# A change to a kernel

A Trainium2 kernel in raw Bass. Each change is traced through the code before it is run; then its result is given, and at the end why.

## The inputs

From the reference program:

~~~python
kernel_name = 'mk_flamingo_gated_d1_seqx_r4_0a0707'
~~~

The reference program's inputs, by name, type and shape:

~~~text
x: float32 [4, 1024, 256]
ctx_768: float32 [4, 154, 192]
mask_BxS2_bk0: bool [4, 154]
g_xattn: float32 [1]
g_ffn: float32 [1]
L0_xattn_W_q: float32 [256, 512]
L0_xattn_W_k: float32 [192, 512]
L0_xattn_W_v: float32 [192, 512]
L0_xattn_W_o: float32 [512, 256]
L0_xattn_b_o: float32 [256]
L0_ffn_gate_w: float32 [32, 256]
L0_ffn_e_bias: float32 [32]
L0_ffn_up_w: float32 [32, 128, 256]
L0_ffn_down_w: float32 [32, 256, 128]
L0_ffn_shared_up_w: float32 [512, 256]
L0_ffn_shared_down_w: float32 [256, 512]
~~~

## The kernel

This version passes the check below. Parts that the changes do not touch are left out, as marked.

~~~python
from contextlib import ExitStack
import concourse.bass as bass
from concourse import mybir
F32 = mybir.dt.float32
BF16 = mybir.dt.bfloat16
I32 = mybir.dt.int32
U32 = mybir.dt.uint32
U8 = mybir.dt.uint8
ALU = mybir.AluOpType
ACT = mybir.ActivationFunctionType
AX_X = mybir.AxisListType.X
P = 128
EPS = 1e-5
BIG = 3.0e38
RSQRT_MAGIC = 1597463007.0
ROUTED_SCALE = 2.5
N_TOK, D = 4096, 256
NB, J = 4, 154
NH, DH, INNER = 8, 64, 512
KC, MC = D // P, INNER // P
NE, NG, GE, TOPG, TOPK = 32, 8, 4, 4, 6
NT = N_TOK // P
TB = 4
NBLK = NT // TB
JP = 160
NCH = NH * JP // P
N_WIN = 8
BANK_H = (3, 2, 3)
BANK_0 = (0, 3, 5)
HALVES = ((0, 4), (1, 5), (2, 6), (3, 7))
REGION = N_TOK + P
N_TILES = 224
N_PAIRS = N_TILES // 2
DUMMY = NE * REGION
WIN = P + J + P
V_SIZE = N_WIN * P
V_AT = NT * D
K_AT = V_AT + NB * V_SIZE
PROB_AT = K_AT + MC * NB * J
Q_AT = PROB_AT + NCH * P
ATT_AT = Q_AT + MC * P
TAIL = NE * 512
RING_BANKS = (0, 1, 2, 3, 4, 5, 7)
FIRST_Q = 11
HEAD_ORDER = ((0, 0), (1, 1), (0, 1), (1, 2), (2, 2), (3, 3), (2, 3), (3, 4), (4, 5), (5, 6), (4, 6), (5, 7), (6, 7),
              (7, 8), (6, 8), (7, 9))
C_EYE, C_IOTA, C_BASE, C_TRI, C_CUM, C_TILE, C_EXP, C_SEG, C_PAD, C_DST = 0, 128, 160, 192, 320, 448, 672, 673, 674, 675
C_ALL = C_DST + TB * TOPK
PAUSE = 320
R_ID, R_W, R_TO, R_BASE, ROW = D, D + TOPK, D + 2 * TOPK, D + 3 * TOPK, D + 3 * TOPK + 2
GAP = 5
DVE_NORM = tuple(t for t in range(10, NT) if t % 4 in (2, 3))
ROW_0 = DUMMY - TOPK * N_TOK
SEG_END = (4, 8, 12, 16, 20, 24, 28, 30, 31, NT)
NSEG = len(SEG_END)
NTAB = -(-NSEG // 4)
TABLES = [(4 * a, min(4, NSEG - 4 * a) * NE) for a in range(NTAB)]
DONE = [-(-((TOPK * P * t + NE * (P - 1)) // P) // 2) for t in SEG_END[:-1]]
PART_LOAD = {DONE[g] + 4 + 3 * i: 4 * g + i for g in range(6) for i in range(4)}
PART_LOAD.update({DONE[6] + 4 + 2 * i: 24 + i for i in range(4)})
STORED = sum(p + 13 < N_PAIRS for p in PART_LOAD)
N_EARLY, N_LAST = len(PART_LOAD), NT - SEG_END[6]
SHARED_STEP = {2 + 5 * i: i for i in range(8 * (NBLK - GAP) - TB)}
def flamingo_block(nc, x, ctx_t, mask, g_xattn, g_ffn, w_q, w_k, w_v, w_o, b_o, gate_t, e_bias,
                   w_sh, w_moe, consts, out):
    x_tiles = x.rearrange("(t p) d -> p t d", p=P)
    out_tiles = out.rearrange("(t p) d -> t p d", p=P)
    rows = nc.dram_tensor("routed_rows", [DUMMY + NE * P + P, ROW], F32, kind="Internal").ap()
    parts = nc.dram_tensor("token_parts", [TOPK * N_TOK + N_TILES * P, D], F32, kind="Internal").ap()
    part_tiles = parts[0:TOPK * N_TOK, :].rearrange("(t p k) d -> t p (k d)", p=P, k=TOPK)
    with ExitStack() as ctx:
        def sb(name, shape, dt):
            return ctx.enter_context(nc.sbuf_tensor(name, shape, dt))
        def sem(name):
            return ctx.enter_context(nc.semaphore(name))
        ps = ctx.enter_context(nc.psum_tensor("ps", [P, 8, 512], F32))
# ... lines 77 to 88 left out
        cst = sb("cst", [P, C_ALL], F32)
# ... lines 90 to 114 left out
        h_late = hid[:, 1, :, :]
        h_odd = big[:, TAIL:TAIL + 4 * TB * P].rearrange("p (s n) -> p s n", s=4)
        h_shared = [h_late, h_odd] * 3 + [h_late, h_late]
        x_n2b = big[:, TAIL + 4 * TB * P:TAIL + 4 * TB * P + TB * ROW].rearrange("p (t d) -> p t d", t=TB)
        hid_0 = hid[:, 0, :, :].rearrange("p s n -> p (s n)")
        att = sb("att", [P, 3 * NCH * P], F32)
        prob = [att[:, 0:NCH * P], att[:, NCH * P:2 * NCH * P], big[:, PROB_AT:Q_AT]]
        x_n2c = att[:, 0:TB * ROW].rearrange("p (t d) -> p t d", t=TB)
        prob_t = att[:, 2 * NCH * P:3 * NCH * P]
        xt = att[:, 0:1024].rearrange("p (r n) -> p r n", r=2)
        h_t = att[:, 1616:2128].rearrange("p (r n) -> p r n", r=2)
        w_up = [att[:, i:i + 512].rearrange("p (j n) -> p j n", j=2) for i in (1104, 2128)]
        x2t = [a.rearrange("p (c n) -> p c n", c=KC) for a in (
            hid_0[:, 0:1024], hid_0[:, 1024:2048], mid[:, 0:1024], mid[:, 1024:2048], mid[:, 2048:3072],
            mid[:, 12 * ROW:12 * ROW + 1024], mid[:, 12 * ROW + 1024:12 * ROW + 2048], att[:, 2816:3840])]
        sums = big[:, 0:N_LAST * TOPK * D].rearrange("p (r k d) -> p r k d", r=N_LAST, k=TOPK)
        parts_sb = [a.rearrange("p (k d) -> p k d", k=TOPK) for a in (
            big[:, TAIL:TAIL + TOPK * D], big[:, TAIL + TOPK * D:TAIL + 2 * TOPK * D],
            x_n2[:, :, :].rearrange("p t d -> p (t d)")[:, 0:TOPK * D])]
# ... lines 134 to 157 left out
        run = sb("run", [P, (NSEG + 1) * NE], BF16)
        live = run[:, NSEG * NE:(NSEG + 1) * NE]
# ... lines 160 to 171 left out
        tiles_i = x_n1[:, 0, 0:4 * NTAB].bitcast(I32)
# ... lines 173 to 240 left out
        s_sca = [sem(f"rows_scattered_{i}") for i in range(3)]
# ... lines 242 to 247 left out
        s_row = sem("tile_table_ready")
        s_zf = sem("padding_cleared")
        s_ld = [sem(f"rows_loaded_{i}") for i in range(6)]
        s_xtp = sem("rows_t_psum")
        s_xts = sem("rows_t")
        s_eup = sem("expert_hidden_psum")
        s_ewu = sem("expert_up_weights_copied")
# ... lines 255 to 257 left out
        s_pick = sem("row_weights_ready")
        s_ys = [sem(f"expert_out_scattered_{i}") for i in range(8)]
        s_pl = [sem(f"parts_loaded_{i}") for i in range(3)]
        s_pl2 = [sem(f"late_parts_loaded_{i}") for i in range(N_LAST)]
        s_pp = sem("parts_psum")
        s_pause = sem("scatter_paused")
        s_fin = sem("tile_finished")
        s_st = sem("output_stored")
        norm_sets = [x_n2[:, 0:TB, :], x_n2[:, TB:2 * TB, :], x_n2b, x_n2c]
        def normed_blk(b):
            return norm_sets[b % 3 if b < NBLK - 1 else 3]
        def normed(t):
            return normed_blk(t // TB)[:, t % TB, :]
        block = ctx.enter_context(nc.Block())
        def map_groups():
            for b in range(0, NB, 2):
                for m in range(MC):
                    yield "k", b // 2, m
                for i in range(2):
                    for n in range(2):
                        yield "v", b + i, n
        groups = list(map_groups())
        def saved(eng, g):
            return (g + 2) // 2 if eng == 0 else (g + 1) // 2
        @block.sync
        def _(sp):
# ... lines 284 to 291 left out
            sp.dma_start(rows[DUMMY:DUMMY + NE * P, :].rearrange("(t p) d -> p t d", p=P),
                         pad_row[:].unsqueeze(1).broadcast_to([P, NE, ROW])).then_inc(s_zf, 16)
            sp.wait_ge(s_xb, NT)
            for i in range(2):
                sp.wait_ge(s_xn1, NT // 2 * (i + 1))
                sp.dma_start(w_exp[:, 8 * i:8 * i + 8, :], w_moe[:, 8 * i:8 * i + 8, :]).then_inc(s_we[i], 16)
            sp.wait_ge(s_av, NT)
            sp.dma_start(w_exp[:, 16:NE, :], w_moe[:, 16:NE, :]).then_inc(s_we[2], 16)
            sp.wait_ge(s_end, 1)
            regs = [[sp.alloc_register(f"sp_row_{i}_{j}") for j in range(4)] for i in range(4)]
            for q in range(NE // 4):
                sp.load(regs[q % 4], end_i[0:1, 4 * q:4 * q + 4])
                for j in range(4):
                    at = sp.snap(regs[q % 4][j], min_val=0, max_val=DUMMY)
                    sp.dma_start(rows[bass.ds(at, P), :], pad_row[:]).then_inc(s_zf, 16)
            for i in range(3):
                sp.wait_ge(s_sca[i], 16 * 24 * len(range(i, NBLK, 3)))
            sp.wait_ge(s_zf, 16 * (NE + 1))
            sp.wait_ge(s_row, 1)
            sp.wait_ge(s_up, 4 * 5)
            def load_rows(p):
                if p % 2 == 0:
                    sp.load(regs[p // 2 % 4], row_i[0:1, 2 * p:2 * p + 4])
                if p >= 6:
                    sp.wait_ge(s_xtp, p - 5)
                    sp.wait_ge(s_pick, (p - 6) // 2 + 1)
                for j in range(2):
                    at = sp.snap(regs[p // 2 % 4][p % 2 * 2 + j], min_val=0, max_val=DUMMY + NE * P)
                    sp.dma_start(ring[:, p % 6, j, :], rows[bass.ds(at, P), :]).then_inc(s_ld[p % 6], 16)
            def store(t):
                sp.wait_ge(s_fin, t + 1)
                sp.dma_start(out_tiles[t], x_all[:, t, :]).then_inc(s_st, 16)
            for p in range(N_PAIRS):
                load_rows(p)
                if p - 13 in PART_LOAD:
                    store(PART_LOAD[p - 13])
            sp.wait_ge(s_edn, N_PAIRS)
            for i in range(N_LAST):
                t = NT - N_LAST + i
                if t in SEG_END:
                    done = DONE[SEG_END.index(t) + 1] if t < SEG_END[-2] else N_PAIRS
                    for j in range(8):
                        sp.wait_ge(s_ys[j], 32 * -(-(done - j) // 8))
                sp.dma_start(sums[:, i, :, :].rearrange("p k d -> p (k d)"), part_tiles[NT - N_LAST + i]).then_inc(s_pl2[i], 16)
            for t in range(STORED, NT - N_LAST):
# ... lines 337 to 339 left out
        def _(pool):
# ... lines 341 to 353 left out
            def add_bias(t):
                if t % 8 == 0:
                    pool.wait_ge(s_x[t // 8], 16)
                nc.gpsimd.tensor_tensor(x_all[:, t, :], x_in[:, t, :], bias_o[:], ALU.add).then_inc(s_xb, 1)
# ... lines 358 to 360 left out
            def normalise(T):
                pool.wait_ge(s_rs, T + 1)
                p3 = prob[T % 3].rearrange("p (h j) -> p h j", h=NH)[:, :, 0:J]
                nc.gpsimd.tensor_tensor(p3, p3, rsum[:, T % 2, :].unsqueeze(2).broadcast_to([P, NH, J]),
                                        ALU.mult).then_inc(s_pn, 1)
            paused = [0]
            def pause():
                if paused[0]:
                    pool.wait_ge(s_pause, paused[0])
                else:
                    pool.wait_ge(s_xb, NT)
                paused[0] += 1
                nc.gpsimd.memset(bias_o[:].bitcast(BF16)[:, 0:PAUSE], 0.0).then_inc(s_pause, 1)
            def scatter(i):
                t, k = i // TOPK, i % TOPK
                if t % TB == 0 and k == 0:
                    pool.wait_ge(s_slot, t // TB + 1)
                nc.gpsimd.indirect_dma_start(
                    rows, bass.IndirectOffsetOnAxis(ap=slots[:, t, k:k + 1], axis=0), normed(t), None
                ).then_inc(s_sca[t // TB % 3], 16)
                pause()
            sent = 0
# ... lines 383 to 395 left out
            for p in range(N_PAIRS):
                pool.wait_ge(s_ey[p % 2], p // 2 + 1)
                for j in range(2):
                    nc.gpsimd.indirect_dma_start(
                        parts, bass.IndirectOffsetOnAxis(ap=place[:, p // 2 % 8, p % 2 * 2 + j:p % 2 * 2 + j + 1], axis=0),
                        y_sb[p % 8][:, j * D:(j + 1) * D], None,
                        bounds_check=bound, oob_is_err=False).then_inc(s_ys[p % 8], 16)
                    pause()
        @block.scalar
        def _(act):
            A = nc.scalar
# ... lines 407 to 411 left out
            act.dma_start(gates[:, 1:2], g_ffn.partition_broadcast(P)).then_inc(s_const, 16)
            act.dma_start(cst[:], consts).then_inc(s_const, 16)
            act.dma_start(bias_o[:], b_o.partition_broadcast(P)).then_inc(s_const, 16)
            act.dma_start(bias_e[:], e_bias.partition_broadcast(P)).then_inc(s_const, 16)
# ... lines 416 to 420 left out
            def save_x1t(T):
                act.wait_ge(s_hx, T + 1)
                A.activation(x1t[:, :, :].rearrange("p c n -> p (c n)"), ps[:, 6, 0:256], ACT.Copy).then_inc(s_x1t, 1)
            def save_q(T):
                act.wait_ge(s_qp, T + 1)
                A.activation(q_t[:, :, :].rearrange("p m n -> p (m n)"), ps[:, 6, :], ACT.Copy).then_inc(s_q, 1)
            for g, (kind, b, n) in enumerate(groups):
                if g % 2:
# ... lines 429 to 435 left out
                if g == 8:
                    act.wait_ge(s_wq, 32)
                    A.activation(wo, wo, ACT.Copy, scale=tanh_g[:, 0:1]).then_inc(s_wos, 1)
                if kind == "k":
                    A.activation(k_all[:, n, 2 * b * J:2 * (b + 1) * J], ps[:, bank, 0:2 * J], ACT.Copy,
                                 scale=DH ** -0.5).then_inc(s_ma, 1)
                else:
                    A.activation(v_all[b][:, 512 * n:512 * n + 512], ps[:, bank, :], ACT.Copy).then_inc(s_ma, 1)
            def exps(T, q):
                act.wait_ge(s_max, 3 * T + q + 1)
                if q == 0 and T >= 3:
                    act.wait_ge(s_ptp, 2 * T - 4)
                for i in range(BANK_H[q]):
                    h = BANK_0[q] + i
                    ins = A.activation(prob[T % 3][:, h * JP:h * JP + J], ps[:, q, i * J:(i + 1) * J], ACT.Exp,
                                       bias=nmax[:, T % 2, h:h + 1], accum_out=esum[:, T % 2, h:h + 1])
                ins.then_inc(s_exp, 1)
            def save_prob_t(T, g):
                if g <= 1:
                    act.wait_ge(s_ptp, 2 * T + g + 1)
                if g == 0 and T >= 1:
                    act.wait_ge(s_hx, T + 4)
                n = 256 if g == 2 else 512
                A.activation(prob_t[:, 512 * g:512 * g + n], ps[:, 3 + g % 2, 0:n], ACT.Copy).then_inc(s_pt, 1)
            def save_heads(T):
                act.wait_ge(s_hx, T + 5)
                A.activation(att_t, ps[:, 7, :], ACT.Copy).then_inc(s_at, 1)
            def hidden(i, s):
                act.wait_ge(s_up, 4 * i + s + 1)
                if s == 0 and i >= 2:
                    act.wait_ge(s_dn, 2 * (i - 1))
                h = h_shared[i][:, s, :]
                A.activation(h, ps[:, s, :], ACT.Relu).then_inc(s_relu, 1)
                act.drain()
                A.activation(h, h, ACT.Square).then_inc(s_h, 1)
            def hidden_late(i, s):
                act.wait_ge(s_up, 4 * i + s + 1)
                if s == 0 and i == GAP:
                    act.wait_ge(s_dn, 2 * GAP)
                if s == 0 and i > GAP:
                    act.wait_ge(s_dn2, 4 * (i - GAP))
                h = h_late[:, s, :]
                A.activation(h, ps[:, 4, :], ACT.Relu).then_inc(s_relu, 1)
                act.drain()
                A.activation(h, h, ACT.Square).then_inc(s_h, 1)
            def save_x2t(b, j):
                act.wait_ge(s_x2p, b + 1)
                if b == NBLK - 1:
                    act.wait_ge(s_av, NT)
                A.activation(x2t[b][:, :, 256 * j:256 * j + 256].rearrange("p c (t n) -> p c t n", t=2),
                             ps[:, 5 - j, :].rearrange("p (t c n) -> p c t n", t=2, c=KC), ACT.Copy).then_inc(s_x2t, 1)
            def logits_exp(b):
                act.wait_ge(s_lg, b + 1)
                if b >= 1:
                    act.wait_ge(s_lt, b)
                A.activation(exp_t[:], ps[:, 5, 0:P], ACT.Exp, scale=-1.0).then_inc(s_le, 1)
# ... lines 492 to 516 left out
                    hidden(i, s)
            save_x2t(7, 0)
            save_x2t(7, 1)
            logits_exp(7)
            for i in range(2, GAP):
                for s in range(4):
                    hidden(i, s)
            def save_rows_t(p):
                act.wait_ge(s_xtp, p + 1)
                A.activation(xt[:, p % 2, :], ps[:, p % 2, :], ACT.Copy).then_inc(s_xts, 1)
            regs = [[act.alloc_register(f"act_exp_{i}_{j}") for j in range(4)] for i in range(2)]
            def copy_up(p):
                if p == 0:
                    act.wait_ge(s_row, 1)
                    for i in range(3):
                        act.wait_ge(s_we[i], 16)
                if p % 2 == 0:
                    act.load(regs[p // 2 % 2], exp_i[0:1, 2 * p:2 * p + 4])
                for j in range(2):
                    e = act.snap(regs[p // 2 % 2][p % 2 * 2 + j], min_val=0, max_val=NE - 1)
                    ins = A.activation(w_up[p % 2][:, j, :], w_exp[:, bass.ds(e, 1), 0:256].rearrange("p a n -> p (a n)"), ACT.Copy)
                ins.then_inc(s_ewu, 1)
            def save_out(p):
                act.wait_ge(s_edn, p + 1)
                act.wait_ge(s_pick, p // 2 + 1)
                if p >= 8:
                    act.wait_ge(s_ys[p % 8], 32 * (p // 8))
                for j in range(2):
                    ins = A.activation(y_sb[p % 8][:, j * D:(j + 1) * D], ps[:, 6, j * D:(j + 1) * D], ACT.Copy,
                                       scale=pair_w[:, p // 2 % 8, j, 0:1])
                ins.then_inc(s_ey[0], 1)
            def load_parts(t):
                if t in (0, *SEG_END):
                    done = DONE[(0, *SEG_END).index(t)]
                    for i in range(8):
                        act.wait_ge(s_ys[i], 32 * -(-(done - i) // 8))
                if t == 0:
                    act.wait_ge(s_dn, 2 * GAP)
                if t >= 3:
                    act.wait_ge(s_fin, t - 2)
                act.dma_start(parts_sb[t % 3].rearrange("p k d -> p (k d)"), part_tiles[t]).then_inc(s_pl[t % 3], 16)
            for p in range(2):
                save_rows_t(p)
                copy_up(p)
            for p in range(N_PAIRS + 1):
# ... lines 562 to 566 left out
                if p in SHARED_STEP and SHARED_STEP[p] % 8 < 4:
                    hidden_late(GAP + SHARED_STEP[p] // 8, SHARED_STEP[p] % 8)
                if p in PART_LOAD:
                    load_parts(PART_LOAD[p])
            for t in range(NT - N_LAST, NT):
                act.wait_ge(s_fin, t + 1)
                act.dma_start(out_tiles[t], x_all[:, t, :]).then_inc(s_st, 16)
        @block.vector
        def _(dve):
            V = nc.vector
# ... lines 577 to 599 left out
            def stats(t):
                dve.wait_ge(s_x[t // 8], 16)
                for i in range(2):
                    V.bn_stats(st1[:, t % 4 + i, :], x_in[:, t + i, :])
                dve.drain()
                for i in range(2):
                    V.bn_aggr(mv1[:, t + i, :], st1[:, t % 4 + i, :])
            def norm_in_scale(a, b):
                dve.drain()
                n = slice(a, b)
                newton(mv1[:, n, 1], rstd1[:, n], nwt[:, 0, n], nwt[:, 1, n], nwt[:, 2, n])
            def norm_in(T):
                if T >= 2:
                    dve.wait_ge(s_hx, T - 1)
                V.tensor_scalar(x_n1[:, T % 2, :], x_in[:, T, :], mv1[:, T, 0:1], rstd1[:, T:T + 1],
                                ALU.subtract, ALU.mult).then_inc(s_xn1, 1)
# ... lines 616 to 635 left out
            def maxima(T, q):
                if q == 0:
                    dve.wait_ge(s_sc, T + 1)
                h, n = BANK_0[q], BANK_H[q]
                V.tensor_reduce(nmax[:, T % 2, h:h + n], ps[:, q, 0:n * J].rearrange("p (a j) -> p a j", a=n),
                                op=ALU.max, axis=AX_X, negate=True).then_inc(s_max, 1)
            def invert(T):
                dve.wait_ge(s_exp, 3 * T + 3)
                V.reciprocal(rsum[:, T % 2, :], esum[:, T % 2, :]).then_inc(s_rs, 1)
            def normalise(T):
                p3 = prob[T % 3].rearrange("p (h j) -> p h j", h=NH)[:, :, 0:J]
                V.tensor_tensor(p3, p3, rsum[:, T % 2, :].unsqueeze(2).broadcast_to([P, NH, J]), ALU.mult).then_inc(s_pnv, 1)
            def residual(T):
                dve.wait_ge(s_av, T + 1)
                dve.wait_ge(s_xb, T + 1)
                V.tensor_tensor(x_all[:, T, :], ps[:, 7, 0:D], x_all[:, T, :], ALU.add).then_inc(s_x1, 1)
                dve.drain()
                V.bn_stats(st2[:], x_all[:, T, :])
                dve.drain()
                V.bn_aggr(mv2[:, T % (2 * TB), :], st2[:])
            def norm_out(b):
# ... lines 657 to 695 left out
                if 3 <= b < NBLK - 1:
                    dve.wait_ge(s_x2p, b - 2)
                    dve.wait_ge(s_sca[b % 3], 16 * 24 * (b // 3))
                for i in range(TB):
                    T = TB * b + i
                    V.tensor_scalar(normed(T)[:, 0:D], x_all[:, T, :], mv[:, i, 0:1], rstd2[:, i:i + 1],
                                    ALU.subtract, ALU.mult).then_inc(s_xn2, 1)
            def add_shared(i, h):
                dve.wait_ge(s_dn, 2 * i + h + 1)
                x2 = x_all[:, TB * i + 2 * h:TB * i + 2 * h + 2, :].rearrange("p t d -> p (t d)")
                V.scalar_tensor_tensor(x2, ps[:, 6 + h, :], tanh_g[:, 1:2], x2, ALU.mult, ALU.add).then_inc(s_acc, 1)
            def add_late(t):
                dve.wait_ge(s_dn2, t - TB * GAP + 1)
                V.scalar_tensor_tensor(x_all[:, t, :], ps[:, 5, t % 2 * D:(t % 2 + 1) * D], tanh_g[:, 1:2], x_all[:, t, :],
                                       ALU.mult, ALU.add).then_inc(s_acc2, 1)
# ... lines 711 to 756 left out
            def router_slots(b):
# ... lines 758 to 760 left out
                V.tensor_reduce(run_d[:], sel[:].rearrange("p t e -> p e t"), op=ALU.add, axis=AX_X)
                if TB * b + 2 in SEG_END:
                    V.tensor_tensor(run_h[:], sel[:, 2, :], sel[:, 3, :], ALU.add)
                dve.drain()
                V.tensor_tensor(key[:], key[:], sel[:], ALU.mult)
                V.tensor_tensor(live, live, run_d[:], ALU.add)
                dve.drain()
                for i in range(TB):
                    V.max(best[:, i, :], key[:, i, :])
                dve.drain()
                V.tensor_copy(normed_blk(b)[:, :, R_ID:R_ID + TOPK], best[:, :, 0:TOPK])
                V.tensor_scalar(slots[:, TB * b:TB * b + TB, :], best[:, :, 0:TOPK], -1.0, None, ALU.add)
                if TB * b + 3 in SEG_END:
                    seg = SEG_END.index(TB * b + 3) + 1
                    V.tensor_tensor(run[:, seg * NE:(seg + 1) * NE], live, sel[:, 3, :], ALU.subtract)
                if TB * b + 2 in SEG_END:
                    seg = SEG_END.index(TB * b + 2) + 1
                    V.tensor_tensor(run[:, seg * NE:(seg + 1) * NE], live, run_h[:], ALU.subtract)
                if TB * (b + 1) in SEG_END[:-1]:
                    seg = SEG_END.index(TB * (b + 1)) + 1
                    V.tensor_copy(run[:, seg * NE:(seg + 1) * NE], live)
                V.tensor_tensor(hot[:], key[:].unsqueeze(2).broadcast_to([P, TB, TOPK, NE]),
                                best[:, :, 0:TOPK].unsqueeze(3).broadcast_to([P, TB, TOPK, NE]), ALU.is_equal)
                dve.drain()
                V.tensor_tensor(picked[:], hot[:], score[:].unsqueeze(2).broadcast_to([P, TB, TOPK, NE]), ALU.mult)
                dve.drain()
            def router_weights(b):
                r = normed_blk(b)
                w = weight[:]
                V.tensor_reduce(w, picked[:], op=ALU.add, axis=AX_X)
                V.tensor_scalar(r[:, :, R_TO:R_TO + TOPK], cst[:, C_DST:C_DST + TB * TOPK].rearrange("p (t k) -> p t k", t=TB),
                                float(TB * b * P * TOPK), None, ALU.add)
                dve.drain()
                V.tensor_reduce(total[:], w, op=ALU.add, axis=AX_X)
                dve.drain()
                V.tensor_scalar(total[:], total[:], 1e-20, None, ALU.add)
                dve.drain()
                V.reciprocal(total[:], total[:])
# ... lines 799 to 834 left out
            add_shared(0, 1)
            router_groups(7)
            router_select(7)
            router_slots(7)
            router_weights(7)
            add_shared(1, 0)
            add_shared(1, 1)
            dve.wait_ge(s_cnt, 1)
            V.scalar_tensor_tensor(end_i[:], ps[0:1, 4, 32:32 + NE], -1.0, base_e[0:1, :], ALU.add, ALU.add).then_inc(s_end, 1)
            V.tensor_scalar(tiles_i, ps[:, 4, 0:4 * NTAB], float(P - 1), None, ALU.add)
            dve.drain()
            V.tensor_scalar(tiles_i, tiles_i, 7, None, ALU.logical_shift_right)
            dve.drain()
            V.tensor_copy(tiles_c.rearrange("p s a n -> p (s a n)"), tiles_i)
            dve.drain()
            V.tensor_tensor(tiles_bf[:], tiles_c[:, 0, :, :], tiles_c[:, 1, :, :], ALU.subtract)
            V.tensor_tensor(tiles_f, tiles_c[:, 0, :, :], tiles_c[:, 1, :, :], ALU.subtract).then_inc(s_til, 1)
            V.tensor_scalar(spill, iota_t, float(P), cst[:, C_PAD:C_PAD + 1], ALU.mult, ALU.add)
            dve.drain()
            V.tensor_scalar(tile_key[:], spill, float(ROW_0 + 1 - TOPK * N_TOK), None, ALU.add)
            dve.wait_ge(s_cum, 1)
            V.tensor_copy(cum[:], ps[:, 4, 64:64 + 2 * NTAB:2])
            dve.drain()
            V.tensor_tensor(excl[:], cum[:], tiles_f[:, :, 0], ALU.subtract)
            V.tensor_tensor(skip[:], tiles_c[:, 0, :, 0], cum[:], ALU.subtract)
            dve.drain()
            for a, (_, n) in enumerate(TABLES):
                V.tensor_scalar(skip_m[0:n, a * P:(a + 1) * P], skip[0:n, a:a + 1].broadcast_to([n, P]), float(P),
                                cst[0:n, C_SEG:C_SEG + 1], ALU.mult, ALU.add)
                V.tensor_scalar(inside[0:n, a, 0:N_TILES], cst[0:n, C_TILE:C_TILE + N_TILES], excl[0:n, a:a + 1], None, ALU.is_ge)
            dve.drain()
            for a, (_, n) in enumerate(TABLES):
# ... lines 867 to 871 left out
            dve.drain()
            V.tensor_scalar(row_i[:], tile_key[0:1, :], -1.0, None, ALU.add).then_inc(s_row, 1)
            for i in range(2, GAP):
                add_shared(i, 0)
                add_shared(i, 1)
            def pick_rows(q):
                for p in (2 * q, 2 * q + 1):
                    dve.wait_ge(s_ld[p % 6], 32 * (p // 6 + 1))
                    if q >= 8:
                        dve.wait_ge(s_ys[p % 8], 32 * (p // 8 - 1))
                r = ring[:, 2 * q % 6:2 * q % 6 + 2, :, :].rearrange("p a j d -> p (a j) d")
                V.tensor_tensor(is_e[:], r[:, :, R_ID:R_ID + TOPK], tile_key[:, 4 * q:4 * q + 4].unsqueeze(2).broadcast_to([P, 4, TOPK]),
# ... lines 884 to 891 left out
                V.tensor_tensor(place[:, q % 8, :], pair_w[:, q % 8, :, 1], to_spill[:], ALU.add).then_inc(s_pick, 1)
            def relu_square(p):
                dve.wait_ge(s_eup, p + 1)
                h, r = ps[:, 2 + p % 2, 0:256], relu[p % 2]
                V.tensor_scalar(r, h, 0.0, None, ALU.max)
                dve.drain()
                V.scalar_tensor_tensor(h_t[:, p % 2, :], h, 0.0, r, ALU.max, ALU.mult).then_inc(s_eht, 1)
            def save_out(p):
                dve.wait_ge(s_edn, p + 1)
                if p >= 8:
                    dve.wait_ge(s_ys[p % 8], 32 * (p // 8))
                w = pair_w[:, p // 2 % 8, 2:4, 0]
                V.tensor_tensor(y_sb[p % 8].rearrange("p (j d) -> p j d", j=2),
                                ps[:, 7, :].rearrange("p (j d) -> p j d", j=2),
                                w.unsqueeze(2).broadcast_to([P, 2, D]), ALU.mult).then_inc(s_ey[1], 1)
            def add_parts(t, step):
                g = parts_sb[t % 3]
                if step == 0:
                    dve.wait_ge(s_pl[t % 3], 16 * (t // 3 + 1))
                    V.tensor_tensor(g[:, 0:3, :], g[:, 0:3, :], g[:, 3:6, :], ALU.add)
                elif step == 1:
                    V.tensor_tensor(g[:, 0, :], g[:, 0, :], g[:, 1, :], ALU.add)
                    V.tensor_tensor(x_all[:, t, :], x_all[:, t, :], g[:, 2, :], ALU.add)
                else:
                    V.tensor_tensor(x_all[:, t, :], x_all[:, t, :], g[:, 0, :], ALU.add).then_inc(s_fin, 1)
            pick_rows(0)
# ... lines 918 to 948 left out
        def _(pe):
            M = nc.tensor.matmul
            pe.wait_ge(s_clr, 1)
            pe.wait_ge(s_wk, 16)
            def normed_1_t(T):
                pe.wait_ge(s_xn1, T + 1)
                if T == 0:
                    pe.wait_ge(s_ready, 1)
                else:
                    pe.wait_ge(s_q, T)
                for c in range(KC):
                    ins = nc.tensor.transpose(ps[:, 6, c * P:(c + 1) * P], x_n1[:, T % 2, c * P:(c + 1) * P], ident)
                ins.then_inc(s_hx, 1)
            def queries(T):
                pe.wait_ge(s_x1t, T + 1)
                for m in range(MC):
                    for c in range(KC):
                        ins = M(ps[:, 6, m * P:(m + 1) * P], wq[:, c, m * P:(m + 1) * P], x1t[:, c, :],
                                start=c == 0, stop=c == KC - 1, skip_group_check=True)
                ins.then_inc(s_qp, 1)
# ... lines 969 to 994 left out
            normed_1_t(1)
            pe.wait_ge(s_ma, saved(0, len(groups) - 1))
            pe.wait_ge(s_mv, saved(1, len(groups) - 1))
            pe.wait_ge(s_mask, 1)
            def bank_free(T, q):
                if T >= 1:
                    pe.wait_ge(s_exp, 3 * T - 2 + q)
            def mask_row(b, q):
                r = slice(0, DH) if q == 0 else slice(DH, 2 * DH)
                return M(ps[:, q, 0:BANK_H[q] * J].rearrange("p (h j) -> p h j", j=J), ones_bf[r, :],
                         mask_bf[r, b:b + 1, :].broadcast_to([DH, BANK_H[q], J]), start=True, stop=False,
                         skip_group_check=True)
            def head(b, m, half):
                h = HALVES[m][half]
                q = 0 if h < BANK_0[1] else 1 if h < BANK_0[2] else 2
                r = slice(half * DH, (half + 1) * DH)
                at = (h - BANK_0[q]) * J
                return M(ps[:, q, at:at + J], q_t[r, m, :], k_all[r, m, b * J:(b + 1) * J], start=False, stop=True,
                         skip_group_check=True)
# ... lines 1014 to 1048 left out
            def heads_out(T):
# ... lines 1050 to 1052 left out
                for i, (h, c) in enumerate(HEAD_ORDER):
                    if i in (0, 7, 13):
                        pe.wait_ge(s_pt, 3 * T + (0, 7, 13).index(i) + 1)
                    at = (h % 4 + c % 5) * P + h // 4 * DH
                    ins = M(ps[h % 2 * DH:(h % 2 + 1) * DH, 7, h // 2 * P:(h // 2 + 1) * P], v_all[b][:, at:at + DH],
# ... lines 1058 to 1061 left out
            def attn_out(T):
                pe.wait_ge(s_at, T + 1)
                if T == 0:
                    pe.wait_ge(s_wos, 1)
                for m in range(MC):
                    ins = M(ps[:, 7, 0:D], att_t[:, m * P:(m + 1) * P], wo[:, m, :], start=m == 0, stop=m == MC - 1,
                            skip_group_check=True)
                ins.then_inc(s_av, 1)
            def normed_2_t(b, j):
# ... lines 1071 to 1075 left out
                for i in range(2):
                    T = TB * b + 2 * j + i
# ... lines 1078 to 1082 left out
            def logits(b):
                pe.wait_ge(s_x2t, 2 * b + 2)
                for c in range(KC):
                    for i in range(TB):
                        ins = M(ps[i * NE:(i + 1) * NE, 5, 0:P], gate_w[:, c, :], x2t[b][:, c, i * P:(i + 1) * P],
                                start=c == 0, stop=c == KC - 1, skip_group_check=True)
                ins.then_inc(s_lg, 1)
            def logits_t(b):
                pe.wait_ge(s_le, b + 1)
                nc.tensor.transpose(ps[:, 5, 0:P], exp_t[:], ident).then_inc(s_lt, 1)
            def ranks(b):
                pe.wait_ge(s_sel, b + 1)
                if b >= 1:
                    pe.wait_ge(s_slot, b)
                o = ps[:, 5, 0:P].rearrange("p (t e) -> p t e", t=TB)
                M(o, tri_bf[:], sel[:], start=True, stop=False, skip_group_check=True)
                M(o, ones_bf[:], live.unsqueeze(1).broadcast_to([P, TB, NE]), start=False, stop=False, skip_group_check=True)
                for i in range(TB - 1):
                    ins = M(o[:, i + 1:TB, :], ones_bf[:], sel[:, i:i + 1, :].broadcast_to([P, TB - 1 - i, NE]),
                            start=False, stop=i == TB - 2, skip_group_check=True)
                ins.then_inc(s_rk, 1)
# ... lines 1104 to 1116 left out
            def down(i, h):
                if h == 0:
                    pe.wait_ge(s_h, 4 * i + 4)
                if i == 0:
                    pe.wait_ge((s_q, s_x1)[h], NT)
                else:
                    pe.wait_ge(s_acc, 2 * i - 1 + h)
                for t in (2 * h, 2 * h + 1):
                    for s in range(4):
                        ins = M(ps[:, 6 + h, t % 2 * D:(t % 2 + 1) * D], h_shared[i][:, s, t * P:(t + 1) * P], down_sh[:, s, :],
                                start=s == 0, stop=s == 3, skip_group_check=True)
                ins.then_inc(s_dn, 1)
            def up_late(i, s):
                if s == 0:
                    pe.wait_ge(s_x2t, 2 * i + 2)
                pe.wait_ge(s_relu, 4 * i + s)
                for c in range(KC):
                    ins = M(ps[:, 4, :], up_sh[:, c, s, :], x2t[i][:, c, :], start=c == 0, stop=c == KC - 1)
                ins.then_inc(s_up, 1)
            def down_late(t):
                if t % TB == 0:
                    pe.wait_ge(s_h, t + TB)
                if t > TB * GAP:
                    pe.wait_ge(s_acc2, t - TB * GAP)
                for s in range(4):
                    ins = M(ps[:, 5, t % 2 * D:(t % 2 + 1) * D], h_late[:, s, t % TB * P:(t % TB + 1) * P], down_sh[:, s, :],
                            start=s == 0, stop=s == 3, skip_group_check=True)
                ins.then_inc(s_dn2, 1)
# ... lines 1145 to 1188 left out
            down(1, 1)
            pe.wait_ge(s_slot, NBLK)
            for a, (s, n) in enumerate(TABLES):
                for i in range(2):
                    at = 2 * (i * NTAB + a)
                    M(ps[0:n, 4, at:at + 2], run[:, (s + 1 - i) * NE:(s + 1 - i) * NE + n], ones_bf[:, 0:2], start=True, stop=True,
                      skip_group_check=True)
            M(ps[:, 4, 32:32 + NE], ones_bf[:], live, start=True, stop=True, skip_group_check=True).then_inc(s_cnt, 1)
            up(3, 0)
            up(3, 1)
# ... lines 1199 to 1225 left out
            def rows_t(p):
                pe.wait_ge(s_ld[p % 6], 32 * (p // 6 + 1))
                if p == 0:
                    pe.wait_ge(s_relu, 4 * GAP)
                for j in range(2):
                    for c in range(KC):
                        ins = nc.tensor.transpose(ps[:, p % 2, j * 256 + c * P:j * 256 + (c + 1) * P],
                                                  ring[:, p % 6, j, c * P:(c + 1) * P], ident)
                ins.then_inc(s_xtp, 1)
            def expert(p, j):
                return pe.snap(regs[p // 2 % 2][p % 2 * 2 + j], min_val=0, max_val=NE - 1)
            def expert_up(p):
                pe.wait_ge(s_xts, p + 1)
                pe.wait_ge(s_ewu, p + 1)
                for j in range(2):
                    for c in range(KC):
                        ins = M(ps[:, 2 + p % 2, j * P:(j + 1) * P], w_up[p % 2][:, j, c * P:(c + 1) * P],
                                xt[:, p % 2, j * 256 + c * P:j * 256 + (c + 1) * P],
                                start=c == 0, stop=c == KC - 1, skip_group_check=True)
                ins.then_inc(s_eup, 1)
            def expert_down(p):
                if p % 2 == 0:
                    pe.load(regs[p // 2 % 2], exp_i[0:1, 2 * p:2 * p + 4])
                pe.wait_ge(s_eht, p + 1)
                if p < 2:
                    pe.wait_ge(s_acc, 2 * GAP - 1 + p)
                elif p % 2 == 0:
                    pe.wait_ge(s_ey[0], p // 2)
                for j in range(2):
                    e = expert(p, j)
                    ins = M(ps[:, 6 + p % 2, j * D:(j + 1) * D], h_t[:, p % 2, j * P:(j + 1) * P],
                            w_exp[:, bass.ds(e, 1), 256:512].rearrange("p a n -> p (a n)"),
                            start=True, stop=True, skip_group_check=True)
                ins.then_inc(s_edn, 1)
# ... lines 1260 to 1281 left out
_INS = ["x", "ctx_t", "mask", "g_xattn", "g_ffn", "w_q", "w_k", "w_v", "w_o", "b_o", "gate_t", "e_bias",
        "w_sh", "w_moe", "consts"]
def kernel(x, ctx_768, mask_BxS2_bk0, g_xattn, g_ffn, L0_xattn_W_q, L0_xattn_W_k, L0_xattn_W_v, L0_xattn_W_o,
# ... lines 1285 to 1292 left out
    def by_rows(a, chunks):
        a = np.asarray(a, f32)
        full = np.zeros((chunks * P, a.shape[1]), f32)
        full[:a.shape[0]] = a
        return full.reshape(chunks, P, -1).transpose(1, 0, 2)
    def by_halves(a):
        a = np.asarray(a, f32)
        return a.reshape(a.shape[0], NH, DH)[:, [h for pair in HALVES for h in pair], :].reshape(a.shape[0], -1)
    up, down = np.asarray(L0_ffn_up_w), np.asarray(L0_ffn_down_w)
    ups = up.transpose(2, 0, 1).reshape(KC, P, NE, P).transpose(1, 2, 0, 3).reshape(P, NE, 2 * P)
    downs = down.transpose(2, 0, 1)
    sup = np.asarray(L0_ffn_shared_up_w).reshape(4, P, KC, P).transpose(3, 2, 0, 1).reshape(P, -1)
    sdn = np.asarray(L0_ffn_shared_down_w).reshape(D, 4, P).transpose(2, 1, 0).reshape(P, -1)
    consts = np.zeros((P, C_ALL), f32)
    consts[:, C_EYE:C_EYE + P] = np.eye(P)
    consts[:, C_IOTA:C_IOTA + NE] = np.arange(NE)
    consts[:, C_BASE:C_BASE + NE] = np.arange(NE) * REGION + 1
    consts[:, C_TRI:C_TRI + P] = np.triu(np.ones((P, P)), 1)
    consts[:, C_CUM:C_CUM + P] = np.triu(np.ones((P, P)))
    consts[:, C_TILE:C_TILE + N_TILES] = np.arange(N_TILES)
    consts[:, C_EXP] = np.arange(P) % NE
    consts[:, C_SEG] = np.arange(P) % NE * REGION - ROW_0
    consts[:, C_PAD] = TOPK * N_TOK + np.arange(P)
    consts[:, C_DST:] = (np.arange(P)[:, None, None] * TOPK + np.arange(TB)[:, None] * P * TOPK + np.arange(TOPK)).reshape(P, -1)
    arrays = {
        "x": x.reshape(-1, D),
        "ctx_t": by_rows(np.asarray(ctx_768).transpose(2, 0, 1).reshape(-1, NB * J), 2),
        "mask": np.asarray(mask_BxS2_bk0),
        "g_xattn": np.asarray(g_xattn), "g_ffn": np.asarray(g_ffn),
        "w_q": by_rows(by_halves(L0_xattn_W_q), KC), "w_k": by_rows(by_halves(L0_xattn_W_k), 2),
        "w_v": by_rows(L0_xattn_W_v, 2), "w_o": by_rows(L0_xattn_W_o, MC),
        "b_o": np.asarray(L0_xattn_b_o), "gate_t": by_rows(np.asarray(L0_ffn_gate_w).T, KC),
        "e_bias": np.asarray(L0_ffn_e_bias),
        "w_sh": np.concatenate([sup, sdn], axis=1),
        "w_moe": np.concatenate([ups, downs], axis=2),
        "consts": consts,
    }
    nc = bacc.Bacc("TRN2", target_bir_lowering=False, num_devices=1)
    feeds, args = {}, []
    for name in _INS:
        a = np.ascontiguousarray(arrays[name])
        feeds[f"in_{name}"] = a
        args.append(nc.dram_tensor(f"in_{name}", a.shape, mybir.dt.from_np(a.dtype), kind="ExternalInput").ap())
    out = nc.dram_tensor("out", arrays["x"].shape, F32, kind="ExternalOutput").ap()
# ... lines 1337 to 1340 left out
~~~

## The check

Each version is built for the chip and then run in the instruction-level simulator with its race detector on. The run must end, and the outputs must be finite and agree with the reference within bounds. A version can fail by a data race, a semaphore race, a deadlock, NaN or inf, wrong values, a read of memory that it has not written, or a refusal by the build. The simulator fills memory that was never written with NaN and refuses most reads of bytes that still belong to an earlier tile.

## Change 1, to the kernel above

~~~diff
--- before.py
+++ after.py
@@ -45,18 +45,22 @@
 HEAD_ORDER = ((0, 0), (1, 1), (0, 1), (1, 2), (2, 2), (3, 3), (2, 3), (3, 4), (4, 5), (5, 6), (4, 6), (5, 7), (6, 7),
               (7, 8), (6, 8), (7, 9))
 C_EYE, C_IOTA, C_BASE, C_TRI, C_CUM, C_TILE, C_EXP, C_SEG, C_PAD, C_DST = 0, 128, 160, 192, 320, 448, 672, 673, 674, 675
-C_ALL = C_DST + TB * TOPK
+C_UP = C_DST + TB * TOPK
 PAUSE = 320
 R_ID, R_W, R_TO, R_BASE, ROW = D, D + TOPK, D + 2 * TOPK, D + 3 * TOPK, D + 3 * TOPK + 2
 GAP = 5
 DVE_NORM = tuple(t for t in range(10, NT) if t % 4 in (2, 3))
 ROW_0 = DUMMY - TOPK * N_TOK
-SEG_END = (4, 8, 12, 16, 20, 24, 28, 30, 31, NT)
+EARLY, EARLY_PAIRS = 8, 8
+SEG_END = (EARLY, EARLY, 12, 16, 20, 24, 28, 30, 31, NT)
 NSEG = len(SEG_END)
 NTAB = -(-NSEG // 4)
+C_ALL = C_UP + 4 * NTAB
 TABLES = [(4 * a, min(4, NSEG - 4 * a) * NE) for a in range(NTAB)]
 DONE = [-(-((TOPK * P * t + NE * (P - 1)) // P) // 2) for t in SEG_END[:-1]]
-PART_LOAD = {DONE[g] + 4 + 3 * i: 4 * g + i for g in range(6) for i in range(4)}
+assert (TOPK * P * EARLY - NE * (P - 1)) // P >= 2 * EARLY_PAIRS
+PART_READY = {0: DONE[1], 8: DONE[2], 12: DONE[3], 16: DONE[4], 20: DONE[5], 24: DONE[6]}
+PART_LOAD = {DONE[1] + 4 + 12 * t // 5: t for t in range(24)}
 PART_LOAD.update({DONE[6] + 4 + 2 * i: 24 + i for i in range(4)})
 STORED = sum(p + 13 < N_PAIRS for p in PART_LOAD)
 N_EARLY, N_LAST = len(PART_LOAD), NT - SEG_END[6]
@@ -121,7 +125,8 @@
         prob = [att[:, 0:NCH * P], att[:, NCH * P:2 * NCH * P], big[:, PROB_AT:Q_AT]]
         x_n2c = att[:, 0:TB * ROW].rearrange("p (t d) -> p t d", t=TB)
         prob_t = att[:, 2 * NCH * P:3 * NCH * P]
-        xt = att[:, 0:1024].rearrange("p (r n) -> p r n", r=2)
+        xt_early = h_odd[:, 0:2, :]
+        xt_late = att[:, 0:1024].rearrange("p (r n) -> p r n", r=2)
         h_t = att[:, 1616:2128].rearrange("p (r n) -> p r n", r=2)
         w_up = [att[:, i:i + 512].rearrange("p (j n) -> p j n", j=2) for i in (1104, 2128)]
         x2t = [a.rearrange("p (c n) -> p c n", c=KC) for a in (
@@ -268,6 +273,8 @@
             return norm_sets[b % 3 if b < NBLK - 1 else 3]
         def normed(t):
             return normed_blk(t // TB)[:, t % TB, :]
+        def xt(p):
+            return (xt_early if p < EARLY_PAIRS else xt_late)[:, p % 2, :]
         block = ctx.enter_context(nc.Block())
         def map_groups():
             for b in range(0, NB, 2):
@@ -304,9 +311,8 @@
                 for j in range(4):
                     at = sp.snap(regs[q % 4][j], min_val=0, max_val=DUMMY)
                     sp.dma_start(rows[bass.ds(at, P), :], pad_row[:]).then_inc(s_zf, 16)
-            for i in range(3):
-                sp.wait_ge(s_sca[i], 16 * 24 * len(range(i, NBLK, 3)))
-            sp.wait_ge(s_zf, 16 * (NE + 1))
+            for i in range(EARLY // TB):
+                sp.wait_ge(s_sca[i], 16 * 24)
             sp.wait_ge(s_row, 1)
             sp.wait_ge(s_up, 4 * 5)
             def load_rows(p):
@@ -322,6 +328,10 @@
                 sp.wait_ge(s_fin, t + 1)
                 sp.dma_start(out_tiles[t], x_all[:, t, :]).then_inc(s_st, 16)
             for p in range(N_PAIRS):
+                if p == EARLY_PAIRS:
+                    for i in range(3):
+                        sp.wait_ge(s_sca[i], 16 * 24 * len(range(i, NBLK, 3)))
+                    sp.wait_ge(s_zf, 16 * (NE + 1))
                 load_rows(p)
                 if p - 13 in PART_LOAD:
                     store(PART_LOAD[p - 13])
@@ -523,7 +533,7 @@
                     hidden(i, s)
             def save_rows_t(p):
                 act.wait_ge(s_xtp, p + 1)
-                A.activation(xt[:, p % 2, :], ps[:, p % 2, :], ACT.Copy).then_inc(s_xts, 1)
+                A.activation(xt(p), ps[:, p % 2, :], ACT.Copy).then_inc(s_xts, 1)
             regs = [[act.alloc_register(f"act_exp_{i}_{j}") for j in range(4)] for i in range(2)]
             def copy_up(p):
                 if p == 0:
@@ -539,6 +549,8 @@
             def save_out(p):
                 act.wait_ge(s_edn, p + 1)
                 act.wait_ge(s_pick, p // 2 + 1)
+                if p == 6:
+                    act.wait_ge(s_sca[1], 16 * 24 * 2)
                 if p >= 8:
                     act.wait_ge(s_ys[p % 8], 32 * (p // 8))
                 for j in range(2):
@@ -546,10 +558,9 @@
                                        scale=pair_w[:, p // 2 % 8, j, 0:1])
                 ins.then_inc(s_ey[0], 1)
             def load_parts(t):
-                if t in (0, *SEG_END):
-                    done = DONE[(0, *SEG_END).index(t)]
+                if t in PART_READY:
                     for i in range(8):
-                        act.wait_ge(s_ys[i], 32 * -(-(done - i) // 8))
+                        act.wait_ge(s_ys[i], 32 * -(-(PART_READY[t] - i) // 8))
                 if t == 0:
                     act.wait_ge(s_dn, 2 * GAP)
                 if t >= 3:
@@ -779,6 +790,8 @@
                 if TB * (b + 1) in SEG_END[:-1]:
                     seg = SEG_END.index(TB * (b + 1)) + 1
                     V.tensor_copy(run[:, seg * NE:(seg + 1) * NE], live)
+                    if TB * (b + 1) == EARLY:
+                        V.tensor_copy(run[:, (seg + 1) * NE:(seg + 2) * NE], live)
                 V.tensor_tensor(hot[:], key[:].unsqueeze(2).broadcast_to([P, TB, TOPK, NE]),
                                 best[:, :, 0:TOPK].unsqueeze(3).broadcast_to([P, TB, TOPK, NE]), ALU.is_equal)
                 dve.drain()
@@ -841,7 +854,7 @@
             add_shared(1, 1)
             dve.wait_ge(s_cnt, 1)
             V.scalar_tensor_tensor(end_i[:], ps[0:1, 4, 32:32 + NE], -1.0, base_e[0:1, :], ALU.add, ALU.add).then_inc(s_end, 1)
-            V.tensor_scalar(tiles_i, ps[:, 4, 0:4 * NTAB], float(P - 1), None, ALU.add)
+            V.tensor_tensor(tiles_i, ps[:, 4, 0:4 * NTAB], cst[:, C_UP:C_UP + 4 * NTAB], ALU.add)
             dve.drain()
             V.tensor_scalar(tiles_i, tiles_i, 7, None, ALU.logical_shift_right)
             dve.drain()
@@ -898,6 +911,8 @@
                 V.scalar_tensor_tensor(h_t[:, p % 2, :], h, 0.0, r, ALU.max, ALU.mult).then_inc(s_eht, 1)
             def save_out(p):
                 dve.wait_ge(s_edn, p + 1)
+                if p == 7:
+                    dve.wait_ge(s_sca[2], 16 * 24 * 2)
                 if p >= 8:
                     dve.wait_ge(s_ys[p % 8], 32 * (p // 8))
                 w = pair_w[:, p // 2 % 8, 2:4, 0]
@@ -1240,7 +1255,7 @@
                 for j in range(2):
                     for c in range(KC):
                         ins = M(ps[:, 2 + p % 2, j * P:(j + 1) * P], w_up[p % 2][:, j, c * P:(c + 1) * P],
-                                xt[:, p % 2, j * 256 + c * P:j * 256 + (c + 1) * P],
+                                xt(p)[:, j * 256 + c * P:j * 256 + (c + 1) * P],
                                 start=c == 0, stop=c == KC - 1, skip_group_check=True)
                 ins.then_inc(s_eup, 1)
             def expert_down(p):
@@ -1313,7 +1328,10 @@
     consts[:, C_EXP] = np.arange(P) % NE
     consts[:, C_SEG] = np.arange(P) % NE * REGION - ROW_0
     consts[:, C_PAD] = TOPK * N_TOK + np.arange(P)
-    consts[:, C_DST:] = (np.arange(P)[:, None, None] * TOPK + np.arange(TB)[:, None] * P * TOPK + np.arange(TOPK)).reshape(P, -1)
+    consts[:, C_UP:] = P - 1
+    consts[0:NE, C_UP:C_UP + 2] = 0
+    consts[NE:2 * NE, C_UP + 2 * NTAB:C_UP + 2 * NTAB + 2] = 0
+    consts[:, C_DST:C_UP] = (np.arange(P)[:, None, None] * TOPK + np.arange(TB)[:, None] * P * TOPK + np.arange(TOPK)).reshape(P, -1)
     arrays = {
         "x": x.reshape(-1, D),
         "ctx_t": by_rows(np.asarray(ctx_768).transpose(2, 0, 1).reshape(-1, NB * J), 2),
~~~

### Trace

1. Hunks in order.
   - Constants: `SEG_END` becomes (8, 8, 12, ..., 32), with new `EARLY`, `EARLY_PAIRS`, `C_UP`, `PART_READY` and a new `PART_LOAD`; `cst` grows 12 columns.
   - `xt` becomes a function: `xt_early` in `h_odd` (inside `big`) for p < 8, `xt_late` in `att` after.
   - SP waits only `s_sca[0]` and `s_sca[1]` at 384 before pairs 0-7; the full `s_sca` totals and `s_zf` move to p == 8.
   - ScalarE: `save_rows_t` target; `save_out(6)` waits `s_sca[1]` at 768; `load_parts` uses `PART_READY`.
   - VectorE: a second copy into `run`; `tiles_i` made by `tensor_tensor` with `cst`; `save_out(7)` waits `s_sca[2]` at 768.
   - PE: `expert_up` reads `xt(p)`.
   - Host: `consts` columns `C_UP` and a bounded `C_DST` slice.

2. Numbers. NSEG = 10, NTAB = 3, `TABLES` = (0,128), (4,128), (8,64): unchanged. The assert: (6144 - 4064)//128 = 16 >= 16 holds. DONE[0] = DONE[1] = ceil(79/2) = 40; DONE[2] = 52, DONE[3] = 64, DONE[4] = 76, DONE[5] = 88, DONE[6] = 100. PART_LOAD keys run 44, 46, 48, 51, ..., 99 for t = 0..23, then 104, 106, 108, 110. They are distinct. STORED counts keys below 99: t = 0..22, 23 tiles, and `range(STORED, NT - N_LAST)` takes the rest.

3. Are the parts loads late enough? t = 8 loads at 63 against DONE 52; t = 12 at 72 against 64; t = 16 at 82 against 76; t = 20 at 92 against 88; t = 24 at 104 against 100. ScalarE waits for pairs it has itself already saved. `PART_READY[24] = DONE[6]` covers tiles 24-27, ending at segment end 28. The mapping is right. The DVE step schedule that consumes `PART_LOAD` is in left-out lines.

4. Segment tables. `SEG_END.index(8)` = 0, so seg = 1; `run[1]` is written and the added line writes `run[2]`, both from a drained `live`. PE's `run[:, (s + 1 - i) * NE...]` gives, at a = 0, ends in columns 0:2 and starts in columns 6:8. `consts[0:NE, C_UP:C_UP + 2] = 0` floors the end of segment 0, and `consts[NE:2 * NE, C_UP + 2 * NTAB...] = 0` floors the start of segment 1. So segment 0 holds only full tiles of the first 8 token tiles, and segment 1 their partial tiles: consistent. Total tiles per expert still end at a ceiling, at most 224.

5. Is `tensor_tensor(tiles_i, ps[:, 4, 0:12], cst[...], ALU.add)` legal? One input is in PSUM and the other in SBUF; the Trainium skill's PSUM page allows at most one PSUM tensor input. Both are 12 wide. Closed.

6. Do early loads read unwritten `rows`? At least 16 full tiles exist, so pairs 0-7 read rows filled by blocks 0 and 1 only. Block 0 and block 1 scatters count 24 x 16 = 384 on `s_sca[0]` and `s_sca[1]`. Could block 3 or 4 meet those 384? `norm_out(3)` and `norm_out(4)` wait `s_sca[b % 3]` at 384 (printed: `16 * 24 * (b // 3)`) before rewriting the set, and their scatters follow through `s_slot`. So 384 means exactly the first block. Padding rows lie beyond full tiles, so moving `s_zf` to p == 8 is safe.

7. `xt_early` is `big[TAIL : TAIL + 1024]`. `h_odd` holds hidden blocks 1 and 3; `down(3)` must finish reading before `save_rows_t(0)`. That copy waits `s_xtp` >= 1 from `rows_t(0)`. Matmuls complete in program order, and `rows_t` is defined after the printed `up(3, ...)` calls; the `down(3)` call is in left-out lines. `x_n2b` starts at TAIL + 2048, clear of it. `parts_sb[0]` covers TAIL..TAIL+1536, but its first load is at step 44 behind `s_ys` of 40 pairs. At p = 8 the target becomes `att[0:1024]`, over `x_n2c` (0:1104). `rows_t(8)` waits on a load SP issues only after all `s_sca` totals, so block 7 has been sent. `w_up` begins at 1104, just past it.

8. `save_out` guards. `y_sb[p % 8]` is defined in left-out lines, but the two waits show that slots 6 and 7 lie over norm sets. Set 1 (`x_n2[:, TB:2 * TB]`) serves blocks 1 and 4; block 7 uses set 3 through `normed_blk`. Yet `scatter` increments `s_sca[t // TB % 3]`, and 7 % 3 = 1. So `s_sca[1]` receives blocks 1, 4 and 7, in all 1152, matching SP's `len(range(1, 8, 3))` = 3.

9. Question: can block 7's increments meet `act.wait_ge(s_sca[1], 768)` before block 4's 24 scatters are complete? Block 7's scatter needs `s_slot` >= 8. `norm_out(7)` skips the wait, by `if 3 <= b < NBLK - 1`. Before it, `norm_out(5)` waits `s_sca[2]` at 384 and `norm_out(6)` waits `s_sca[0]` at 768; neither concerns block 4. On Pool, `pause()` waits on `s_pause` from its own memset (its first call on `s_xb`), not on any DMA. No printed wait places block 4's completion ahead of block 7's issue.

10. Does the common queue order them? The Trainium skill's DMA page states that DMAs through one engine are not ordered in completion, that nothing orders DMAs across the 16 engines, and that two DMAs in flight on one semaphore can fill each other's count. Each scatter adds sixteen separate +1s. So 768 can be made of 384 from block 1, some from block 4 and some from block 7. Unless ScalarE already knows more by then, the wait may then pass with a block 4 source still being read, and `A.activation(y_sb[6]...)` may overwrite it. Different increments can meet the wait, unless another edge already gives ScalarE the full count.

11. Does another edge supply the order at p = 6? ScalarE there has `s_edn` >= 7 and `s_pick` >= 4. `s_pick` >= 4 comes from early loads gated on 384 and 384, `s_row`, `s_up`. `s_row` follows `router_slots(7)` but no scatter completion of block 4 or block 7. Before the change SP waited for 1152 here, which was the total and unambiguous; that wait now comes at p = 8.

12. The sibling wait: `s_sca[2]` receives blocks 2 and 5, total 768, so `dve.wait_ge(s_sca[2], 768)` is the full count and closes. Other reused semaphores: `s_ys` pair p waits for pair p - 8 in `save_out`, and `s_ld` pair p waits `s_xtp` p - 5, so each earlier round is complete before the next increments. Only `s_sca[1]` at 768 breaks that discipline.

13. Deadlock: Pool issues all row scatters without depending on ScalarE's step 6 as printed, so the new waits can be met. Pool lines 383-395, which schedule the scatters, are left out.

14. Weighing: values, tables, shapes and early rows hold. The one fault found is the intermediate-count wait on `s_sca[1]`, with block 7 unordered against block 4. The forecast is a semaphore race; the overwrite of slot 6's bytes is only its possible consequence. What remains open is whether left-out Pool or `norm_out` lines order block 7 after block 4.

Verdict before the run: it fails with a semaphore race (chance of passing: 27 in 100).

### Result

The version passed the check. It also gave the right result on a Trainium2 chip.

## Why change 1 passed

A near version failed with a data race:

~~~text
RaceCondition: Single-core race (core 0)
WRITE(att) without proper synchronization with prior op READ(att) that updates rows_scattered_1 to 864, but this WRITE only waited on rows_scattered_1 >= 384. The prior op is SDMA packets on SWDGE queue 0 (qPoolDynamic) engines 0,1,2,3,4,5,6,7,8,9,10,11,12,13,14,15 (#173 on engine 0).
Prior Instruction I-3203 :  PL DMACopy out=[dt.float32@routed_rows_set:[[276, 139392], [1, 276]]] in=[dt.float32@att_set:[[3840, 128], [1, 276]], dt.uint32@slots_set+173:[[192, 128], [1, 1]], R[Pool_last_index_3201]] queue=qPoolDynamic mode=Copy oob_is_err=True cce_op=AluOpType.bypass single_packet=False ant_dge_precooked=False  update:S[rows_scattered_1]+=16
[cut]
~~~

From that version to this one:

~~~diff
--- before.py
+++ after.py
@@ -126,5 +126,6 @@
         x_n2c = att[:, 0:TB * ROW].rearrange("p (t d) -> p t d", t=TB)
         prob_t = att[:, 2 * NCH * P:3 * NCH * P]
-        xt = att[:, 0:1024].rearrange("p (r n) -> p r n", r=2)
+        xt_early = h_odd[:, 0:2, :]
+        xt_late = att[:, 0:1024].rearrange("p (r n) -> p r n", r=2)
         h_t = att[:, 1616:2128].rearrange("p (r n) -> p r n", r=2)
         w_up = [att[:, i:i + 512].rearrange("p (j n) -> p j n", j=2) for i in (1104, 2128)]
@@ -273,4 +274,6 @@
         def normed(t):
             return normed_blk(t // TB)[:, t % TB, :]
+        def xt(p):
+            return (xt_early if p < EARLY_PAIRS else xt_late)[:, p % 2, :]
         block = ctx.enter_context(nc.Block())
         def map_groups():
@@ -531,5 +534,5 @@
             def save_rows_t(p):
                 act.wait_ge(s_xtp, p + 1)
-                A.activation(xt[:, p % 2, :], ps[:, p % 2, :], ACT.Copy).then_inc(s_xts, 1)
+                A.activation(xt(p), ps[:, p % 2, :], ACT.Copy).then_inc(s_xts, 1)
             regs = [[act.alloc_register(f"act_exp_{i}_{j}") for j in range(4)] for i in range(2)]
             def copy_up(p):
@@ -547,4 +550,6 @@
                 act.wait_ge(s_edn, p + 1)
                 act.wait_ge(s_pick, p // 2 + 1)
+                if p == 6:
+                    act.wait_ge(s_sca[1], 16 * 24 * 2)
                 if p >= 8:
                     act.wait_ge(s_ys[p % 8], 32 * (p // 8))
@@ -907,4 +912,6 @@
             def save_out(p):
                 dve.wait_ge(s_edn, p + 1)
+                if p == 7:
+                    dve.wait_ge(s_sca[2], 16 * 24 * 2)
                 if p >= 8:
                     dve.wait_ge(s_ys[p % 8], 32 * (p // 8))
@@ -1249,5 +1256,5 @@
                     for c in range(KC):
                         ins = M(ps[:, 2 + p % 2, j * P:(j + 1) * P], w_up[p % 2][:, j, c * P:(c + 1) * P],
-                                xt[:, p % 2, j * 256 + c * P:j * 256 + (c + 1) * P],
+                                xt(p)[:, j * 256 + c * P:j * 256 + (c + 1) * P],
                                 start=c == 0, stop=c == KC - 1, skip_group_check=True)
                 ins.then_inc(s_eup, 1)
~~~

The riskiest point is letting row pairs start while block 7's scatters are still reading `att`. Block 7 is normalised into `x_n2c = att[:, 0:TB * ROW]`, 1104 columns, and `xt_late` is `att[:, 0:1024]`. SP now starts pairs 0-7 after 384 on `s_sca[0]` and `s_sca[1]`.

The near version kept `xt` in `att` for every pair. Its message gives `slots_set+173`, which is t = 28, k = 5, the sixth scatter of block 7. It brings `rows_scattered_1` to 16 × (24 + 24 + 6) = 864, and the writer had waited only for 384. The writer is not named. It is likely `save_rows_t`, since `h_t` and both `w_up` tiles begin at 1104 or later. The repair's other lines only add waits for 768, on `s_sca[1]` short of 864 and on `s_sca[2]` without block 7, so the move of `xt` is what removes the fault.

Here `xt(p)` sends pairs 0-7 to `h_odd[:, 0:2, :]` in `big`. Pair 8 returns to `att` only behind SP's full `s_sca` totals at `p == EARLY_PAIRS`, through `s_ld` and `s_xtp`.

The waits for 768 in the two `save_out` functions are also new. They presumably guard `y_sb` slots over norm sets, whose layout is left out. No shown run lacks them alone. The `s_sca[1]` one was accepted: in lines that are left out ScalarE reaches `save_out(6)` only after `save_rows_t(9)`, which comes behind SP's wait for the total of 1152, through `s_ld` and `s_xtp`. The message's 864 and `#173` give only a place in issue order, and one queue alone does not order DMAs across its engines.

The trace in hindsight. Step 14 went wrong as a forecast, and it rests on step 10; what step 9 says of the printed waits around block 7 holds. Step 10 says "Different increments can meet the wait" and step 14 turns this into "a semaphore race". The assumption left unchecked was that no left-out line puts SP's wait for 1152 ahead of ScalarE's `save_out(6)`. The printed code alone does not settle that. The near version's message, seen only afterwards, numbers the scatters in issue order, which does not settle it either; the pass agrees with such an order.

By the Trainium skill's DMA page 768 of a possible 1152 is an intermediate count, and no printed line orders the issue of block 7's scatters after the completion of block 4's; but here ScalarE reaches that wait only behind SP's wait for 1152. The passing version still has that wait. One correct chip result alone does not exclude a bad interleaving.

Step 7 did reach the decisive `att` overlap and closed it correctly: early pairs in `big`, `xt_late` only after all totals. It should have been named the main risk. The numbers in steps 2, 3, 4 and 12 recount correctly. Step 3 is false where it says that ScalarE waits for pairs "it has itself already saved": ScalarE's `save_out` reads bank 6, which holds the even pairs, and VectorE saves the odd pairs from bank 7.

To carry over. When a consumer is started before all scatters have completed, list every buffer the remaining scatters still read and check that no early write lands there. For a wait on part of a shared DMA count, check that each increment it does not count is ordered after the wait or after the increments it counts, or that the waiter already comes behind a wait for the total.
